# A change to a kernel

A Trainium2 kernel in raw Bass. Each change is traced through the code before it is run; then its result is given, and at the end why.

## The inputs

From the reference program:

~~~python
kernel_name = 'mk_sandwich_d1_jaxref_r4_9d0476'
~~~

The reference program's inputs, by name, type and shape:

~~~text
L0_attn_x: float32 [4, 1024, 256]
L0_attn_W_dq: float32 [64, 256]
L0_attn_W_uq: float32 [256, 64]
L0_attn_W_dkv: float32 [64, 256]
L0_attn_W_uk: float32 [256, 64]
L0_attn_W_uv: float32 [256, 64]
L0_attn_W_o: float32 [256, 256]
L0_ffn_Wg: float32 [256, 8]
L0_ffn_gamma: float32 [8, 256]
L0_ffn_beta: float32 [8, 256]
L0_ffn_W1: float32 [8, 256, 1024]
L0_ffn_b1: float32 [8, 1024]
L0_ffn_W2: float32 [8, 1024, 256]
L0_ffn_b2: float32 [8, 256]
~~~

## The kernel

This version passes the check below. Parts that the changes do not touch are left out, as marked.

~~~python
from contextlib import ExitStack
import numpy as np
import concourse.bass as bass
from concourse import mybir
F32 = mybir.dt.float32
F32R = mybir.dt.float32r
BF16 = mybir.dt.bfloat16
ALU = mybir.AluOpType
ACT = mybir.ActivationFunctionType
AX = mybir.AxisListType
P = 128
B, T, C = 4, 1024, 256
N = B * T
NH, HS, KVL = 16, 16, 64
CT = C // P
CH = 512
NCH = T // CH
TC = CH // P
TB = T // P
GH = 4
NG = NH // GH
KR = 3 * HS
KM = KR + 2
VW = HS + 1
LN_EPS = 1e-5
SCRATCH = "Internal"
def settle(eng, passed):
    eng.sem_inc(passed, 1)
class Store:
    def __init__(self, nc, ctx, tag):
        self.nc, self.ctx, self.tag = nc, ctx, tag
    def sb(self, name, shape, dt=F32):
        return self.ctx.enter_context(self.nc.sbuf_tensor(f"{self.tag}_{name}", shape, dt))
    def ps(self, name, shape, dt=F32):
        return self.ctx.enter_context(self.nc.psum_tensor(f"{self.tag}_{name}", shape, dt))
    def sem(self, name):
        return self.ctx.enter_context(self.nc.semaphore(f"{self.tag}_{name}"))
NSL = NG
E, F = 8, 1024
HALF_W = C * F // P
# ... lines 41 to 54 stand in the diff
    loaded, qg, kg = slots["loaded"][slot], slots["q"][slot], slots["k"][slot]
    qs, ks = (d[n][bass.ds(b + g // NG, 1)].rearrange("o k c t -> (o k) c t") for n in ("qs", "ks"))
    for h in range(GH):
# ... lines 58 to 64 stand in the diff
    sp.dma_start(slots["v"][slot][:], d["vs"][bass.ds(b * NG + g, 1)].rearrange("o p k w -> (o p) k w")
                 ).then_inc(loaded, 16)
def project(nc, d, keep, slots):
    with ExitStack() as ctx:
        s = Store(nc, ctx, "proj")
        ident = keep["ident"]
        wz = s.sb("wz", [P, CT, P])
        wdq = s.sb("wdq", [KVL, C])
        wuqT = s.sb("wuqT", [P, C])
        wuq = s.sb("wuq", [P, CT, KVL])
        wuk = s.sb("wuk", [P, CT, KVL])
        wuv = s.sb("wuv", [P, CT, KVL])
        woT = s.sb("woT", [P, CT, C])
        amat = s.sb("amat", [KVL, KVL])
        kvw = s.sb("kvw", [P, 2, C])
        x = s.sb("x", [P, 2, TC, C])
# ... lines 81 to 91 left out
        rows01 = s.sb("rows01", [2, 2, 2 * T], F32R)
# ... lines 93 to 96 left out
        w_in = s.sem("w_in")
        x_in = [s.sem(f"x_in{u}") for u in range(2)]
        a_made, a_kept, kv_made, kv_kept = (s.sem(n) for n in ("a_made", "a_kept", "kv_made", "kv_kept"))
        stats_done, mv_done, veps_done, rstd_done, xn_done = (
            s.sem(n) for n in ("stats_done", "mv_done", "veps_done", "rstd_done", "xn_done"))
        consts = s.sem("consts")
        xT_made, xT_kept, z_made, z_kept = (s.sem(n) for n in ("xT_made", "xT_kept", "z_made", "z_kept"))
        qk_made, hi_done, lo_done = (s.sem(n) for n in ("qk_made", "hi_done", "lo_done"))
        v_made, v_kept = s.sem("v_made"), s.sem("v_kept")
        rows_made, rows_stored = s.sem("rows_made"), s.sem("rows_stored")
        stored = [s.sem(f"stored{u}") for u in range(2)]
        PER = 16 * (4 + NG)
        NC = B * NCH
        def exists(c):
            return not isinstance(c, int) or c < NC
        with nc.Block() as block:
            @block.sync
            def _(sp):
                for dst, src in ((ident[:], d["ident"]),
                                 (wuq[:], d["wuq"].rearrange("(k p) m -> p k m", p=P)),
                                 (wuk[:], d["wuk"].rearrange("(k p) m -> p k m", p=P)),
                                 (wuv[:], d["wuv"].rearrange("(k p) m -> p k m", p=P)),
# ... lines 119 to 125 stand in the diff
                for k in range(2):
                    sp.dma_start(d["rows01"][k].rearrange("p h t -> p (h t)"), rows01[:, k].bitcast(F32)
                                 ).then_inc(rows_stored, 16)
                def store(b):
                    for u in range(2):
                        c = b * 2 + u
                        cols = slice(u * CH, (u + 1) * CH)
                        for m, name in ((0, "qs"), (2, "ks")):
                            dst = d[name][bass.ds(b, 1)].rearrange("o k (m p) t -> (o k) p m t", p=P)
# ... lines 135 to 139 left out
                        for g in range(NG):
                            vs = d["vs"][bass.ds(b * NG + g, 1)].rearrange("o p k w -> (o p) k w")
                            sp.dma_start(vs[:, u * TC:(u + 1) * TC, :],
                                         v[:, u, :, g * GH:(g + 1) * GH, :].rearrange("p k h w -> p k (h w)")
                                         ).then_inc(stored[u], 16)
                with sp.Fori(0, B - 1) as b:
                    store(b)
# ... lines 147 to 152 stand in the diff
                for u in range(2):
                    sp.wait_ge(stored[u], PER * B + 1)
            @block.gpsimd
            def _(pool):
                def load(c, u):
                    pool.dma_start(x[:, u], d["x"][bass.ds(c * CH, CH), :].rearrange("(k p) c -> p k c", p=P)
                                   ).then_inc(x_in[u], 16)
                def deviation(c, u):
                    pool.wait_ge(mv_done, c * TC + TC)
                    settle(pool, keep["passed"])
                    pool.tensor_scalar(veps[:, u], mv[:, u, :, 1], LN_EPS, None, ALU.add).then_inc(veps_done, 1)
                    pool.wait_ge(veps_done, c + 1)
                    pool.tensor_tensor(rstd[:, u], veps[:, u], mhalf[:], ALU.pow).then_inc(rstd_done, 1)
# ... lines 166 to 172 stand in the diff
                pool.memset(rows01[:, 0].bitcast(F32), 0.0).then_inc(rows_made, 1)
                pool.memset(rows01[:, 1].bitcast(F32), 1.0).then_inc(rows_made, 1)
                with pool.Fori(0, B - 1) as b:
# ... lines 176 to 181 left out
            def _(dve):
                def moments(c, u, n):
                    dve.wait_ge(x_in[u], n * 16)
                    settle(dve, keep["passed"])
                    for t in range(TC):
                        dve.bn_stats(stats[:, u, t], x[:, u, t]).then_inc(stats_done, 1)
                    dve.wait_ge(stats_done, c * TC + TC)
                    settle(dve, keep["passed"])
                    for t in range(TC):
                        dve.bn_aggr(mv[:, u, t], stats[:, u, t]).then_inc(mv_done, 1)
                def normalise(c, u):
                    dve.wait_ge(rstd_done, c + 1)
                    if not (isinstance(c, int) and c < 2):
                        dve.wait_ge(xT_made, c - 1)
                    for t in range(TC):
# ... lines 197 to 202 stand in the diff
                normalise(0, 0)
                dve.wait_ge(a_made, 1)
                dve.tensor_copy(amat[:], psZ[0:KVL, 0:KVL]).then_inc(a_kept, 1)
                normalise(1, 1)
                dve.wait_ge(kv_made, 1)
                dve.tensor_copy(kvw[KVL:P], psQ[KVL:P, 0:2, 0:C]).then_inc(kv_kept, 1)
# ... lines 209 to 223 left out
            def _(act):
                act.nop().then_inc(z_kept, 1)
                act.nop().then_inc(v_kept, 2)
                for u in range(2):
                    act.nop().then_inc(stored[u], 1)
# ... lines 229 to 235 stand in the diff
                        c = b * 2 + u
                        act.wait_ge(z_made, c + 1)
                        act.activation(z[:, u], psZ[:], ACT.Copy).then_inc(z_kept, 1)
# ... lines 239 to 241 left out
                        for m in range(4):
                            act.wait_ge(qk_made, c * 4 + m + 1)
                            act.activation(hi[:, u, m], psQ[:, m], ACT.Copy).then_inc(hi_done, 1)
                            if m % 2 == 1:
                                act.wait_ge(v_made, c * 2 + m // 2 + 1)
                                for t in range(m - 1, m + 1):
                                    act.activation(v[:, u, t, :, 0:HS], psV[:, t % 2].rearrange("p (h w) -> p h w", h=NH),
# ... lines 249 to 253 left out
            def _(pe):
                def turn(c, u):
                    pe.wait_ge(xn_done, c + 1)
                    if not (isinstance(c, int) and c == 0):
                        pe.wait_ge(xT_kept, c)
                    for t in range(TC):
                        for k in range(CT):
# ... lines 261 to 267 stand in the diff
                for k in range(CT):
                    pe.matmul(psQ[KVL:P, 1, 0:C], wuv[:, k], woT[:, k], start=(k == 0), stop=(k == CT - 1))
                pe.wait_ge(a_kept, 1)
                pe.matmul(psQ[KVL:P, 0, 0:C], amat[:], wdq[:], start=True, stop=True).then_inc(kv_made, 1)
                turn(0, 0)
                pe.wait_ge(kv_kept, 1)
                def body(b):
                    for u in range(2):
# ... lines 276 to 278 left out
                        for k in range(CT):
                            ins = pe.matmul(psZ[:], wz[:, k], xnT[:, u, k], start=(k == 0), stop=(k == CT - 1))
                        ins.then_inc(z_made, 1)
                        if exists(c + 1):
                            turn(c + 1, 1 - u)
# ... lines 284 to 296 left out
BLOCKS = [(c, j) for c in range(NCH) for j in range((c + 1) * TC)]
STEPS = [(c, j, p) for c, j in BLOCKS for p in range(2)]
NB, NS = len(BLOCKS), len(STEPS)
NPT = 4
DIAG = [n for n, (c, j) in enumerate(BLOCKS) if j >= c * TC]
def max_units():
# ... lines 303 to 309 left out
    for i in range(2, TB):
        for h in range(GH):
            add((h,), ((i, 0, min(CH, (i + 1) * P), i),))
        if i == 5:
            for e in range(2):
                add((e, e + 2), ((i, CH, 2 * P, 4 + i),))
        if i > 5:
            for h in range(GH):
                add((h,), ((i, CH, (i - 3) * P, 4 + i),))
    return out
UNITS = max_units()
NU = len(UNITS)
HALF = NU // 4 * 2
NBK = 3
# ... lines 324 to 342 stand in the diff
assert JOBS % NBK == 0 and NB % NPT == 0
# ... lines 344 to 350 stand in the diff
        qg, kg, vg, loaded = slots["q"], slots["k"], slots["v"], slots["loaded"]
        pt = s.sb("pt", [P, NPT, GH, CH])
        pm = s.sb("pm", [P, 2, TB + TC, GH])
        nh = s.sb("nh", [P, GH, 2, TB], F32R)
        mt = s.sb("mt", [GH * 2 * TB, P], F32R)
        ot = s.sb("ot", [P, CH])
        sums = s.sb("sums", [P, 2, TC, GH, VW])
        rec = s.sb("rec", [P, 2, TC, GH])
        minus = s.sb("minus", [P, TC, GH])
        onesb = s.sb("onesb", [1, CH], BF16)
        zeros = s.sb("zeros", [P, C])
        raw = s.sb("raw", [P, HALF_W])
        raw_hi = s.sb("raw_hi", [P, HALF_W], F32R)
        blank_rows = NT * XT // (B * NG)
        assert blank_rows % P == 0
        ps_s = [s.ps(f"ps_s{i}", [P, 2, CH]) for i in range(2)]
# ... lines 367 to 373 stand in the diff
        bank_read = [s.sem(f"bank_read{i}") for i in range(NBK)]
        raw_in, split_hi, split_lo, split_out = (s.sem(n) for n in ("raw_in", "split_hi", "split_lo", "split_out"))
        pm_done, nh_hi, nh_done = (s.sem(n) for n in ("pm_done", "nh_hi", "nh_done"))
        def at(b, g, per, more):
            return b * (NG * per) + (g * per + more)
        def ahead(b, g, n):
            return not isinstance(b, int) or b * NG + g + n < B * NG
        first = [("unit", 0, m) for m in range(NU)] + [("unit", 1, m) for m in range(HALF)]
        first[NU + 6:NU + 6] = [("turn", 0, 0), ("turn", 0, 1)]
        def numbered(b):
            out, n = [], len(first)
            for g in range(NG):
                steps = []
                for k in range(NS):
                    here = [j for j in AFTER[k] if ahead(b, g, j[1])]
                    steps.append([(j, n + i) for i, j in enumerate(here)])
                    n += len(here)
                out.append(steps)
            return out, n
        def turns(b, n):
            return b * (JOBS * NG // NBK) + n // NBK
        with nc.Block() as block:
            @block.sync
            def _(sp):
                def max_rows(g, b, n):
                    sp.wait_ge(bank_read[n % NBK], turns(b, n) + 1)
                    slot = g % NSL
                    for h in range(GH):
                        r = 64 * (h % 2) + KR
                        sp.dma_start(qg[slot][r:r + 2, h // 2, :].bitcast(F32).rearrange("k (t q) -> k t q", q=P),
                                     mt[h * 2 * TB:(h + 1) * 2 * TB, :].bitcast(F32)).then_inc(m_in[slot], 16)
# ... lines 405 to 410 stand in the diff
                def fetch_raw(expert, which):
                    if which == 0:
                        sp.dma_start(raw[:].rearrange("p (k f) -> p k f", k=CT),
                                     d["w1"][bass.ds(expert, 1)].rearrange("o (k p) f -> (o p) k f", p=P)).then_inc(raw_in, 16)
                    else:
                        sp.dma_start(raw[:].rearrange("p (k c) -> p k c", c=C),
                                     d["w2"][bass.ds(expert, 1)].rearrange("o (k p) c -> (o p) k c", p=P)).then_inc(raw_in, 16)
                def keep_split(b, g):
                    sp.wait_ge(split_lo, at(b, g, 2, 2))
                    halves = d["ws"][bass.ds(b * (NG // 2) + g // 2, 1), g % 2]
# ... lines 421 to 426 left out
                max_rows(0, 0, first.index(("turn", 0, 0)))
                sp.wait_ge(started, 2)
                def body(b):
                    for g, steps in enumerate(numbered(b)[0]):
                        if ahead(b, g, 3):
                            sp.wait_ge(pv_done, at(b, g, NB, NPT))
                            load_group(sp, d, slots, b, g + 3)
                        if ahead(b, g, 1):
                            max_rows(g + 1, b, turn_job(steps))
                        keep_split(b, g)
# ... lines 437 to 456 stand in the diff
                    pool.wait_ge(y_done, at(b, g, 2, c + 1))
                    half = 1 - c
                    dst = y[:, b * NG + g + c, half * TC:(half + 1) * TC, :].rearrange("p t (h w) -> p t h w", h=GH)
                    got = sums[:, c]
                    pool.tensor_tensor(rec[:, c], got[:, :, :, HS], minus[:], ALU.pow).then_inc(rec_done, 1)
                    pool.wait_ge(rec_done, at(b, g, 2, c + 1))
                    pool.tensor_tensor(dst, got[:, :, :, 0:HS], rec[:, c].unsqueeze(3).to_broadcast([P, TC, GH, HS]),
                                       ALU.mult).then_inc(y_done, 1)
                def clear(b, g, blk):
                    c, j = BLOCKS[blk]
                    off = (j - c * TC) * P
                    square = pt[:, blk % NPT, :, off:off + P]
                    pool.wait_ge(ex_done, at(b, g, NS, 2 * blk + 2 + 2))
                    pool.affine_select(square, square, [[0, GH], [1, P]], ALU.is_ge, 0.0, base=0,
                                       channel_multiplier=-1).then_inc(masked, 1)
                def split(b, g):
                    pool.wait_ge(raw_in, at(b, g, 16, 16))
                    for n in range(2):
                        part = slice(n * HALF_W // 2, (n + 1) * HALF_W // 2)
                        pool.tensor_copy(raw_hi[:, part], raw[:, part]).then_inc(split_hi, 1)
                    for n in range(2):
                        part = slice(n * HALF_W // 2, (n + 1) * HALF_W // 2)
# ... lines 479 to 481 left out
                for b in range(B):
                    steps, after = numbered(b)
                    for g in range(NG):
                        for k, step in enumerate(steps[g]):
                            if k == TB:
                                split(b, g)
                            for what, n in step:
# ... lines 489 to 494 left out
            def _(pe):
                pe.nop().then_inc(pv_done, NPT)
                pe.wait_ge(started, 1)
                pe.matmul(ps_o[:], onesb[:, 0:P], onesb[:], start=True, stop=True)
# ... lines 499 to 531 stand in the diff
                    pe.wait_ge(nh_done, at(b, g, 1, 1))
                    settle(pe, keep["passed"])
                    return pe.transpose(out[0:GH * 2 * TB, 0:P], nh[:].rearrange("p h k t -> p (h k t)").bitcast(F32), ident[:])
                def turn_out(b, g, c, out):
                    pe.wait_ge(ot_done, at(b, g, 2, c + 1))
                    for t in range(TC):
                        ins = pe.transpose(out[:, t * P:(t + 1) * P], ot[:, t * P:(t + 1) * P], ident[:])
# ... lines 539 to 550 stand in the diff
                    slot, out = g % NSL, ps_s[k % 2]
                    if k == 0:
                        pe.wait_ge(m_in[slot], at(b, g // NSL * NSL, 16, 64))
# ... lines 554 to 562 stand in the diff
                    slot = g % NSL
                    if blk in DIAG:
                        pe.wait_ge(masked, at(b, g, len(DIAG), DIAG.index(blk) + 1))
                    else:
                        pe.wait_ge(ex_done, at(b, g, NS, 2 * blk + 2 + 2))
                    if j == 0:
                        pe.wait_ge(ot_done, at(b, g, 2, 1 + c))
                    off = max(0, (j - c * TC) * P)
                    for h in range(GH):
                        ins = pe.matmul(ps_o[32 * h:32 * h + VW, off:CH], vg[slot][:, j, h * VW:(h + 1) * VW],
                                        pt[:, blk % NPT, h, off:CH], start=(j == 0), stop=(j == (c + 1) * TC - 1))
                    ins.then_inc(pv_done, 1)
                jobs(0, 0, [(what, n) for n, what in enumerate(first)])
                def body(b):
                    for g, steps in enumerate(numbered(b)[0]):
                        for k in range(NS):
# ... lines 579 to 593 left out
            def _(act):
                act.nop().then_inc(ex_done, 2)
                act.nop().then_inc(y_done, 2)
                def fill_mt(b, g, half, n, at_b):
                    act.wait_ge(bank_made[n % NBK], turns(at_b, n) + 1)
                    if half == 1:
                        act.nop().then_inc(bank_read[n % NBK], 1)
                        return
                    if not (isinstance(b, int) and b * NG + g == 0):
                        act.wait_ge(m_in[(g - 1) % NSL], at(b, (g - 1) // NSL * NSL, 16, 64))
                    act.activation(mt[:], ps_m[n % NBK][0:GH * 2 * TB, 0:P], ACT.Copy).then_inc(bank_read[n % NBK], 1)
                def keep_out(b, g, c):
                    act.wait_ge(pv_done, at(b, g, NB, NPT + TC * c))
                    act.activation(ot[:], ps_o[:], ACT.Copy).then_inc(ot_done, 1)
                def keep_sums(b, g, c, n):
                    act.wait_ge(bank_made[n % NBK], turns(b, n) + 1)
                    act.wait_ge(y_done, at(b, g, 2, c + 1))
                    got = ps_m[n % NBK][:].rearrange("p (t h w) -> p t h w", t=TC, h=GH)
                    act.activation(sums[:, c], got[:, :, :, 0:VW], ACT.Copy).then_inc(bank_read[n % NBK], 1)
# ... lines 613 to 615 left out
                def body(b):
                    for g, steps in enumerate(numbered(b)[0]):
                        for k, (c, j, p) in enumerate(STEPS):
                            blk = k // 2
                            act.wait_ge(st_made, at(b, g, NS, k + 1))
                            act.wait_ge(pv_done, at(b, g, NB, blk + 1))
                            off = max(0, (j - c * TC) * P)
                            act.activation(pt[:, blk % NPT, 2 * p:2 * p + 2, off:CH], ps_s[k % 2][:, :, off:CH],
                                           ACT.Exp, scale=HS ** -0.5).then_inc(ex_done, 1)
# ... lines 625 to 639 left out
            def _(dve):
                def unit(b, g, m, src):
                    heads, pieces = UNITS[m]
                    _, _, keys, place = pieces[0]
                    h, src = heads[0], src[:, 0:unit_keys(m)]
                    if len(pieces) > 1:
                        return dve.tensor_reduce(pm[:, g % 2, 0:TB + 1:TB, h:h + 3:2],
                                                 src.rearrange("p (s h k) -> p s h k", h=2, k=keys), AX.X, ALU.max)
                    if len(heads) > 1:
                        return dve.tensor_reduce(pm[:, g % 2, place, h:h + 3:2],
                                                 src.rearrange("p (h k) -> p h k", k=keys), AX.X, ALU.max)
                    return dve.tensor_reduce(pm[:, g % 2, place, h:h + 1], src, AX.X, ALU.max)
                def negate(b, g, n, at_b, stage):
                    q = pm[:, g % 2]
                    if stage == 0:
                        for i in range(n - NBK, n):
                            dve.wait_ge(bank_read[i % NBK], turns(at_b, i) + 1)
                        dve.tensor_tensor(q[:, TC:TB], q[:, TC:TB], q[:, TB:TB + TC], ALU.max).then_inc(pm_done, 1)
# ... lines 658 to 666 left out
                def job(b, g, what, n):
                    kind, more, m = what
# ... lines 669 to 671 left out
                    dve.wait_ge(bank_made[bank], turns(b, n) + 1)
                    unit(b, g + more, m, ps_m[bank]).then_inc(bank_read[bank], 1)
# ... lines 674 to 688 left out
K = 2
# ... lines 690 to 694 left out
TILES = N // P
def route(nc, d, keep):
    with ExitStack() as ctx:
        s = Store(nc, ctx, "route")
        ident = keep["ident"]
        y, xf = keep["y"], keep["xf"]
        wgt, slot, base = keep["wgt"], keep["slot"], keep["base"]
# ... lines 702 to 715 left out
        before = s.sb("before", [P, P], BF16)
# ... lines 717 to 724 left out
        which = s.sb("which", [P, K, TB])
        pick = s.sb("pick", [P, K, TB, E])
        taken = s.sb("taken", [P, TB, E], BF16)
        part = s.sb("part", [P, E])
# ... lines 729 to 734 left out
        zeros = s.sb("zeros", [P, C])
# ... lines 736 to 745 left out
        de = s.sb("de", [P, TILES])
# ... lines 747 to 753 left out
        ps_g = s.ps("ps_g", [P, TB, E])
        ps_r = s.ps("ps_r", [P, TB, E])
        ps_n = s.ps("ps_n", [P, E])
# ... lines 757 to 762 stand in the diff
        turned, turn_kept, gated, ranked, weights_in, slots_in, gb_made = (
            s.sem(n) for n in ("turned", "turn_kept", "gated", "ranked", "weights_in", "slots_in", "gb_made"))
        exp_done, scattered, picked, owned, xf_kept, root_done = (
            s.sem(n) for n in ("exp_done", "scattered", "picked", "owned", "xf_kept", "root_done"))
        counting, counted, pad_known, padded, rows_known = (
            s.sem(n) for n in ("counting", "counted", "pad_known", "padded", "rows_known"))
        def tile(buf, b, t):
            return buf[:, bass.ds(b * TB + t, 1), :].rearrange("p o c -> p (o c)")
        def head_tile(b, t):
            return y[:, bass.ds(b * NG + 1, NG), t, :]
        def by_group(buf, t):
            return buf[:, t].rearrange("p (g w) -> p g w", g=NG)
        with nc.Block() as block:
            @block.sync
            def _(sp):
                for dst, src in ((wg[:], d["wg"].rearrange("(k p) e -> p k e", p=P)), (before[:], d["before"]),
# ... lines 779 to 784 stand in the diff
                for e in range(E):
                    row = sp.value_load(pad[0:1, e:e + 1], min_val=e * CAP, max_val=e * CAP + N)
                    sp.dma_start(d["xs"][bass.ds(row, XT), :].rearrange("(k p) c -> p k c", p=P),
                                 zeros[:].unsqueeze(1).to_broadcast([P, XT // P, C])).then_inc(padded, 16)
                sp.wait_ge(padded, 16 * E)
            @block.gpsimd
            def _(pool):
                pool.memset(mhalf[:], -0.5).then_inc(consts, 1)
                pool.memset(ones[:], 1.0).then_inc(consts, 1)
                pool.memset(ones_sq[:], 1.0).then_inc(consts, 1)
                pool.memset(zeros[:], 0.0).then_inc(consts, 1)
                for which, w in enumerate((w1, w2)):
                    for part in range(2):
                        pool.dma_start(w[part][:].bitcast(F32).rearrange("p k f -> p (k f)"), d["ws"][0, which, part]
                                       ).then_inc(keep["w_in0"], 16)
                pool.wait_ge(consts, 4)
# ... lines 801 to 827 left out
                pool.wait_ge(scattered, 16 * K * TILES)
            @block.vector
            def _(dve):
                dve.wait_ge(consts, 3)
                def moments(n, src, call):
                    settle(dve, keep["passed"])
                    for t in range(TB):
                        dve.bn_stats(stats[:, n, t], src(t)).then_inc(stat, 1)
                    dve.wait_ge(stat, call * TB + TB)
                    settle(dve, keep["passed"])
# ... lines 838 to 843 stand in the diff
                                          by_group(yn, t), ALU.add).then_inc(x1_done, 1)
                    dve.wait_ge(x1_done, b * TB + TB)
                def normalise(b, call):
# ... lines 847 to 853 left out
                def pick_experts(b):
                    n = 0
                    def then(ins):
                        nonlocal n
                        n += 1
                        ins.then_inc(step, 1)
                        dve.wait_ge(step, b * STEPS_B + (n + START))
# ... lines 861 to 883 left out
                    dve.tensor_copy(slot[:, :, bass.ds(b * TB, TB)], slot_f[:]).then_inc(slots_in, 1)
# ... lines 885 to 905 left out
                dve.memset(total[:], 0.0).then_inc(step, 1)
                dve.tensor_scalar(efirst[:], ei[:], float(CAP), None, ALU.mult).then_inc(step, 1)
                dve.wait_ge(step, START)
# ... lines 909 to 915 left out
                def then(ins):
                    nonlocal n
                    n += 1
                    ins.then_inc(step, 1)
                    dve.wait_ge(step, n)
# ... lines 921 to 961 left out
            def _(act):
# ... lines 963 to 970 left out
                def keep_batch(b, call):
# ... lines 972 to 982 left out
                    act.activation(xf[:, bass.ds(b * TB, TB), :], xb[:], ACT.Copy).then_inc(xf_kept, 1)
# ... lines 984 to 992 left out
            def _(pe):
# ... lines 994 to 1025 left out
def experts(nc, d, keep):
    with ExitStack() as ctx:
        s = Store(nc, ctx, "moe")
        ident, base, gb = keep["ident"], keep["base"], keep["gb"]
# ... lines 1030 to 1033 left out
        rows = s.sb("rows", [P, 2, C])
# ... lines 1035 to 1043 left out
        w_in, w_used = [keep["w_in0"], s.sem("w_in1")], s.sem("w_used")
        b_in = [s.sem(f"b_in{r}") for r in range(2)]
        rows_in, turned, xg_done, xh_done, xl_done, h_made, hf_done, hh_done, hl_done, up_done, out_made, o_done, stored = (
            s.sem(n) for n in ("rows_in", "turned", "xg_done", "xh_done", "xl_done", "h_made", "hf_done", "hh_done", "hl_done",
                               "up_done", "out_made", "o_done", "stored"))
        b_used = s.sem("b_used")
        pieces = ((0, 0), (0, 1), (1, 0))
# ... lines 1051 to 1060 left out
        with nc.Block() as block:
            @block.sync
            def _(sp):
# ... lines 1064 to 1066 left out
                def fetch(slots):
                    sp.dma_start(rows[:], slots).then_inc(rows_in, 16)
# ... lines 1069 to 1073 left out
                def tile(r, i):
                    ahead = tile_slots(i + 2)
                    sp.wait_ge(turned, i + 2)
                    fetch(ahead)
                    sp.wait_ge(o_done, i * 2 + 4)
                    sp.dma_start(d["ys"][bass.ds(i * XT, XT), :].rearrange("(k p) c -> p k c", p=P), o[:]
                                 ).then_inc(stored, 16)
# ... lines 1081 to 1087 left out
            def _(pool):
# ... lines 1089 to 1108 left out
            def _(pe):
                pe.nop().then_inc(w_used, 2)
                pe.nop().then_inc(up_done, 1)
                def turn(n):
# ... lines 1113 to 1119 left out
                def tile(r, i):
                    pe.wait_ge(xl_done, i + 1)
                    for f in range(FT):
                        pe.wait_ge(hf_done, i * FT + (f + 1))
                        n = 0
                        for k in range(CT):
                            for a, m in pieces:
                                ins = pe.matmul(ps_h[f % NHB][:], w1[r][a][:, k, f * P:(f + 1) * P], xT[m][:, k],
                                                start=(n == 0), stop=(n == 3 * CT - 1))
                                n += 1
                        ins.then_inc(h_made, 1)
                    turn(i + 2)
                    pe.wait_ge(o_done, i * 2 + 2)
                    for f in range(FT):
                        pe.wait_ge(hl_done, i * FT + (f + 1 + NHB))
                        for t in range(XT // P):
                            for a, m in pieces:
                                ins = pe.matmul(ps_o[t][:], hT[a][:, f, t * P:(t + 1) * P], w2[r][m][:, f],
                                                start=(f == 0 and (a, m) == pieces[0]),
                                                stop=(f == FT - 1 and (a, m) == pieces[-1]))
                    ins.then_inc(out_made, 1)
# ... lines 1141 to 1143 left out
                def leave(last):
                    pe.wait_ge(out_made, last)
# ... lines 1146 to 1148 left out
            def _(act):
# ... lines 1150 to 1159 left out
                def tile(r, i):
                    for f in range(FT):
                        act.wait_ge(h_made, i * FT + (f + 1))
                        act.wait_ge(hl_done, i * FT + (f + 1))
                        act.activation(hf[:, f % NHB], ps_h[f % NHB][:], ACT.Relu, bias=b1[r][:, f:f + 1]).then_inc(hf_done, 1)
                    feed(bass.ds(i + 1, 1), i + 2)
# ... lines 1166 to 1170 left out
            def _(dve):
# ... lines 1172 to 1178 left out
                def tile(r, i):
                    for f in range(FT):
                        dve.wait_ge(hf_done, i * FT + (f + 1 + NHB))
                        dve.tensor_copy(hT[0][:, f], hf[:, f % NHB]).then_inc(hh_done, 1)
                        dve.wait_ge(hh_done, i * FT + (f + 1))
                        dve.tensor_tensor(hT[1][:, f], hf[:, f % NHB], hT[0][:, f], ALU.subtract).then_inc(hl_done, 1)
                    feed(i + 2)
                    dve.wait_ge(out_made, i + 1)
                    dve.wait_ge(stored, i * 16 + 1)
                    for t in range(XT // P):
                        dve.tensor_tensor(o[:, t], ps_o[t][:], b2[r][:], ALU.add).then_inc(o_done, 1)
                def leave(last):
                    dve.wait_ge(o_done, last * 2 + 2)
# ... lines 1192 to 1196 left out
def combine(nc, d, keep):
    with ExitStack() as ctx:
        s = Store(nc, ctx, "comb")
        y, xf, wgt, slot = keep["y"], keep["xf"], keep["wgt"], keep["out_slot"]
# ... lines 1201 to 1213 left out
        gathered = [s.sem(f"gathered{q}") for q in range(NQ)]
        consts, w0, w1, w2, st, ag, ve, rt, rs, zd, done, stored = (
            s.sem(n) for n in ("consts", "w0", "w1", "w2", "st", "ag", "ve", "rt", "rs", "zd", "done", "stored"))
        def part(q):
            return range(ENDS[q], ENDS[q + 1])
        with nc.Block() as block:
            @block.gpsimd
            def _(pool):
                pool.memset(mhalf[:], -0.5).then_inc(consts, 1)
                pool.wait_ge(consts, 1)
# ... lines 1224 to 1242 left out
            def _(act):
                for t in range(TILES):
                    act.activation(acc[:, t], xf[:, t], ACT.Identity, scale=wgt[:, 2, t:t + 1]).then_inc(w0, 1)
# ... lines 1246 to 1251 left out
            def _(dve):
                def attention(q):
                    for t in part(q):
# ... lines 1255 to 1257 left out
                        dve.tensor_tensor(z, z, y[:, b * NG + 1:(b + 1) * NG + 1, t % TB, :], ALU.add).then_inc(done, 1)
                for q in range(NQ):
# ... lines 1260 to 1268 left out
                    for t in part(q):
                        dve.wait_ge(w2, t + 1)
                        dve.bn_stats(stats[:, t], acc[:, t]).then_inc(st, 1)
                    for t in part(q):
# ... lines 1273 to 1279 left out
            def _(sp):
                for q in range(NQ):
                    sp.wait_ge(done, ENDS[q + 1])
# ... lines 1283 to 1302 stand in the diff
        keep["base"] = s.sb("base", [P, E + 1], mybir.dt.int32)
        keep["tile_row"] = s.sb("tile_row", [1, NT + 2], mybir.dt.int32)
        keep["gb"] = s.sb("gb", [P, 2, CT, NT + 2])
        with ExitStack() as inner:
            w = Store(nc, inner, "weights")
            keep["w_in0"] = w.sem("in0")
            keep["w1_0"] = [w.sb(f"w1_0{p}", [P, CT, F], F32R) for p in "hl"]
            keep["w2_0"] = [w.sb(f"w2_0{p}", [P, FT, C], F32R) for p in "hl"]
            route(nc, d, keep)
            experts(nc, d, keep)
        combine(nc, d, keep)
def kernel(**inputs):
    import concourse.bacc as bacc
# ... lines 1316 to 1337 stand in the diff
        "etile": (np.arange(E, dtype=np.float32) * (CAP // XT)).reshape(E, 1),
        "gamma": w["gamma"], "beta": w["beta"], "w1": w["W1"], "w2": w["W2"],
        "b1": w["b1"].reshape(E, FT, P).transpose(2, 0, 1), "b2": w["b2"],
# ... lines 1341 to 1343 left out
    for name in _INS:
        arrays[name] = np.ascontiguousarray(arrays[name])
        d[name] = nc.dram_tensor(f"in_{name}", arrays[name].shape, mybir.dt.from_np(arrays[name].dtype),
                                 kind="ExternalInput").ap()
    d["qs"] = nc.dram_tensor("qs", (B, 2, NH * HS, T), F32, kind=SCRATCH).ap()
    d["ks"] = nc.dram_tensor("ks", (B, 2, NH * HS, T), F32, kind=SCRATCH).ap()
    d["vs"] = nc.dram_tensor("vs", (B * NG, P, TB, GH * VW), F32, kind=SCRATCH).ap()
    d["ws"] = nc.dram_tensor("ws", (E, 2, 2, P, HALF_W), F32, kind=SCRATCH).ap()
    d["rows01"] = nc.dram_tensor("rows01", (2, 2, 2, T), F32, kind=SCRATCH).ap()
    d["xs"] = nc.dram_tensor("xs", (E * CAP, C), F32, kind=SCRATCH).ap()
# ... lines 1354 to 1358 left out
~~~

## The check

Each version is built for the chip and then run in the instruction-level simulator with its race detector on. The run must end, and the outputs must be finite and agree with the reference within bounds. A version can fail by a data race, a semaphore race, a deadlock, NaN or inf, wrong values, a read of memory that it has not written, or a refusal by the build. The simulator fills memory that was never written with NaN and refuses most reads of bytes that still belong to an earlier tile.

## Change 1, to the kernel above

~~~diff
--- before.py
+++ after.py
@@ -41,14 +41,15 @@
 assert B * NG == 2 * E
 def add_slot(slots, s, g):
     slots["q"].append(s.sb(f"q{g}", [P, 2, T], F32R))
-    slots["k"].append(s.sb(f"k{g}", [P, 2, T], F32R))
+    slots["k"].append(s.sb(f"k{g}", [P, GH, T], F32R))
     slots["v"].append(s.sb(f"v{g}", [P, TB, GH * VW]))
     slots["loaded"].append(s.sem(f"loaded{g}"))
+    slots["init"].append(s.sem(f"init{g}"))
 LOADS = 16 * (4 * GH + 3) // NSL
 ONES = 16 * 2
 def load_ones(sp, d, slots, slot):
     for e in range(2):
-        sp.dma_start(slots["k"][slot][64 * e + KR:64 * e + KM].bitcast(F32), d["rows01"][1]
+        sp.dma_start(slots["k"][slot][64 * e + KR:64 * e + KM, e::2, :].bitcast(F32), d["rows01"][1]
                      ).then_inc(slots["loaded"][slot], 16)
 def load_group(sp, d, slots, b, g):
     slot = g % NSL
@@ -58,7 +59,7 @@
         head = g % NG * GH + h
         r, c = 64 * (h % 2), slice(head * HS, (head + 1) * HS)
         for dst, src in ((qg[r:r + HS, h // 2, :], qs[0, c]), (qg[r + HS:r + KR, h // 2, :], qs[:, c]),
-                         (kg[r:r + 2 * HS, h // 2, :], ks[:, c]), (kg[r + 2 * HS:r + KR, h // 2, :], ks[0, c])):
+                         (kg[r:r + 2 * HS, h, :], ks[:, c]), (kg[r + 2 * HS:r + KR, h, :], ks[0, c])):
             sp.dma_start(dst.bitcast(F32), src).then_inc(loaded, 16)
     for e in range(2):
         sp.dma_start(qg[64 * e + KR:64 * e + KM].bitcast(F32), d["rows01"][0]).then_inc(loaded, 16)
@@ -119,7 +120,7 @@
                                  (woT[:], d["woT"].rearrange("(k p) m -> p k m", p=P)),
                                  (wdq[:], d["wdq"]),
                                  (wz[:], d["wz"].rearrange("(k p) m -> p k m", p=P)),
-                                 (wuqT[0:KVL], d["wuqT"]), (keep["pick"][:], d["pick"]),
+                                 (wuqT[0:KVL], d["wuqT"]), (keep["identb"][:], d["identb"]),
                                  (keep["future"][:], d["future"])):
                     sp.dma_start(dst, src).then_inc(w_in, 16)
                 sp.wait_ge(rows_made, 2)
@@ -147,6 +148,7 @@
                 sp.wait_ge(rows_stored, 32)
                 for u in range(2):
                     sp.wait_ge(stored[u], PER + 1)
+                sp.wait_ge(slots["init"][0], 1)
                 load_ones(sp, d, slots, 0)
                 load_group(sp, d, slots, 0, 0)
                 store(B - 1)
@@ -166,7 +168,8 @@
                 load(0, 0)
                 load(1, 1)
                 for n, (dst, value) in enumerate(((mhalf[:], -0.5), (kvw[0:KVL], 0.0), (wuqT[KVL:P], 0.0),
-                                                  (v[:, :, :, :, HS:VW], 1.0))):
+                                                  (v[:, :, :, :, HS:VW], 1.0),
+                                                  (slots["q"][0][:].bitcast(F32), 0.0))):
                     pool.memset(dst, value).then_inc(consts, 1)
                     pool.wait_ge(consts, n + 1)
                 deviation(0, 0)
@@ -197,6 +200,7 @@
                         ins = dve.tensor_scalar(xn[:, u, t], x[:, u, t], mv[:, u, t, 0:1], rstd[:, u, t:t + 1],
                                                 ALU.subtract, ALU.mult)
                     ins.then_inc(xn_done, 1)
+                dve.memset(slots["k"][0][:].bitcast(F32), 0.0).then_inc(slots["init"][0], 1)
                 dve.nop().then_inc(lo_done, 4)
                 moments(0, 0, 1)
                 moments(1, 1, 1)
@@ -229,7 +233,7 @@
                 def keep_xT(c, u):
                     act.wait_ge(xT_made, c + 1)
                     act.activation(xnT[:, u], psX[:], ACT.Copy).then_inc(xT_kept, 1)
-                act.wait_ge(consts, 4)
+                act.wait_ge(consts, 5)
                 keep_xT(0, 0)
                 def body(b):
                     for u in range(2):
@@ -261,7 +265,7 @@
                             ins = pe.transpose(psX[:, k, t * P:(t + 1) * P], xn[:, u, t, k * P:(k + 1) * P], ident[:])
                     ins.then_inc(xT_made, 1)
                 pe.wait_ge(w_in, 16 * 10)
-                pe.wait_ge(consts, 4)
+                pe.wait_ge(consts, 5)
                 for k in range(CT):
                     ins = pe.matmul(psZ[0:KVL, 0:KVL], wuq[:, k], wuk[:, k], start=(k == 0), stop=(k == CT - 1))
                 ins.then_inc(a_made, 1)
@@ -324,19 +328,28 @@
 def unit_keys(m):
     heads, pieces = UNITS[m]
     return len(heads) * sum(keys for _, _, keys, _ in pieces)
+MATMUL, VALUES, SWITCH, MASK = 0.235 / CH, 0.44 / CH, 0.2, 0.125
+def past(k):
+    c, j, _ = STEPS[k]
+    return max(0, (j - c * TC) * P)
 def bank_jobs():
-    work = [("unit", 1, m) for m in range(HALF, NU, 2)] + [("unit", 2, m) for m in range(0, HALF, 2)]
-    cost = [2 * unit_keys(m) + 128 for _, _, m in work]
-    width = [CH - max(0, (j - c * TC) * P) + 96 for c, j, _ in STEPS]
+    work = [("unit", 1, m) for m in range(HALF, NU)] + [("unit", 2, m) for m in range(HALF)]
+    cost = [unit_keys(m) * MATMUL + len(UNITS[m][0]) * MASK * any(k0 + keys == (i + 1) * P for i, k0, keys, _ in UNITS[m][1])
+            for _, _, m in work]
+    taken = [2 * (CH - past(k)) * MATMUL for k in range(NS)]
+    for k in range(1, NS, 4):
+        taken[k] += SWITCH + sum((CH - past(2 * (blk % NB))) * VALUES for blk in (k // 2 - 2, k // 2 - 1))
+    even = (sum(taken) + sum(cost)) / NS
+    room = [max(0, even - t) for t in taken]
     out, step, done = [[] for _ in STEPS], 0, 0
-    for (kind, more, m), c in zip(work, cost):
-        while step < NS - 1 and (done + c / 2) / sum(cost) > sum(width[:step + 1]) / sum(width):
+    for job, c in zip(work, cost):
+        while step < NS - 1 and (done + c / 2) / sum(cost) > sum(room[:step + 1]) / sum(room):
             step += 1
-        out[step] += [(kind, more, m), (kind, more, m + 1)]
+        out[step].append(job)
         done += c
     out[5] += [("out", 0, 0)]
     out[13] += [("out", 0, 1)]
-    out[17] += [("turn", 1, 0), ("turn", 1, 1)]
+    out[16] += [("turn", 1, 0), ("turn", 1, 1)]
     return out
 AFTER = bank_jobs()
 JOBS = sum(len(x) for x in AFTER)
@@ -344,7 +357,7 @@
 def attend(nc, d, keep, slots):
     with ExitStack() as ctx:
         s = Store(nc, ctx, "att")
-        ident, pick, future = keep["ident"], keep["pick"], keep["future"]
+        ident, identb, future = keep["ident"], keep["identb"], keep["future"]
         y = keep["y"]
         for g in range(1, NSL):
             add_slot(slots, s, g)
@@ -367,7 +380,7 @@
         ps_m = [s.ps(f"ps_m{i}", [P, CH]) for i in range(NBK)]
         ps_o = s.ps("ps_o", [P, CH])
         m_in = [s.sem(f"m_in{g}") for g in range(NSL)]
-        started, masked, xf_in, blank = s.sem("started"), s.sem("masked"), s.sem("xf_in"), s.sem("blank")
+        started, masked, blank = s.sem("started"), s.sem("masked"), s.sem("blank")
         st_made, ex_done, pv_done, ot_done, rec_done, y_done = (
             s.sem(n) for n in ("st_made", "ex_done", "pv_done", "ot_done", "rec_done", "y_done"))
         bank_made = [s.sem(f"bank_made{i}") for i in range(NBK)]
@@ -405,6 +418,7 @@
                 def turn_job(steps):
                     return next(n for step in steps for what, n in step if what == ("turn", 1, 0))
                 for g in range(1, NSL):
+                    sp.wait_ge(slots["init"][g], 2)
                     load_ones(sp, d, slots, g)
                     if g < 3:
                         load_group(sp, d, slots, 0, g)
@@ -437,20 +451,18 @@
                         sp.dma_start(d["ys"][bass.ds(b * (NG * blank_rows) + g * blank_rows, blank_rows), :]
                                      .rearrange("(p k) c -> p k c", p=P),
                                      zeros[:].unsqueeze(1).to_broadcast([P, blank_rows // P, C])).then_inc(blank, 16)
-                        if g == 1:
-                            sp.dma_start(keep["xf"][:, bass.ds(b * TB, TB)],
-                                         d["x"][bass.ds(b * T, T), :].rearrange("(k p) c -> p k c", p=P)
-                                         ).then_inc(xf_in, 16)
                 with sp.Fori(0, B - 1) as b:
                     body(b)
                 body(B - 1)
-                sp.wait_ge(xf_in, 16 * B)
                 sp.wait_ge(blank, 16 * B * NG)
             @block.gpsimd
             def _(pool):
                 pool.memset(onesb[:], 1.0).then_inc(started, 1)
                 pool.memset(zeros[:], 0.0).then_inc(started, 1)
                 pool.memset(minus[:], -1.0).then_inc(started, 1)
+                for g in range(1, NSL):
+                    pool.memset(qg[g][:].bitcast(F32), 0.0).then_inc(slots["init"][g], 1)
+                    pool.memset(kg[g][:].bitcast(F32), 0.0).then_inc(slots["init"][g], 1)
                 pool.wait_ge(started, 3)
                 def divide(b, g, c, n):
                     pool.wait_ge(bank_read[n % NBK], turns(b, n) + 1)
@@ -499,33 +511,21 @@
                 def free(b, n):
                     if not (isinstance(b, int) and n < NBK):
                         pe.wait_ge(bank_read[n % NBK], turns(b, n))
-                def units(b, g, m, n):
-                    pieces = UNITS[m][1]
+                def unit(b, g, m, out):
+                    heads, pieces = UNITS[m]
                     slot = g % NSL
                     if m == 0:
                         pe.wait_ge(loaded[slot], at(b, g // NSL * NSL, LOADS, NSL * LOADS + ONES))
-                    at_col, last = 0, [None, None]
+                    end = 0
                     for i, k0, keys, _ in pieces:
-                        for pair in range(len(UNITS[m][0])):
+                        for h in heads:
                             diag = k0 + keys == (i + 1) * P
-                            end = at_col + keys
-                            for e in range(2):
-                                h = UNITS[m + e][0][pair]
-                                rows = slice(64 * e, 64 * e + KM)
-                                if at_col == 0:
-                                    free(b, n + e)
-                                last[e] = pe.matmul(ps_m[(n + e) % NBK][:, at_col:end], qg[slot][rows, h // 2, i * P:(i + 1) * P],
-                                                    kg[slot][rows, h // 2, k0:k0 + keys], start=True, stop=not diag)
+                            ins = pe.matmul(out[:, end:end + keys], qg[slot][:, h // 2, i * P:(i + 1) * P],
+                                            kg[slot][:, h, k0:k0 + keys], start=True, stop=not diag)
+                            end += keys
                             if diag:
-                                for z in range(2):
-                                    for e in range(2):
-                                        rows = slice(64 * e, 64 * e + 64)
-                                        col = end - P + z * (P // 2)
-                                        last[e] = pe.matmul(ps_m[(n + e) % NBK][:, col:col + P // 2], pick[rows, z], future[rows, z],
-                                                            start=False, stop=z == 1)
-                            at_col = end
-                    for e in range(2):
-                        last[e].then_inc(bank_made[(n + e) % NBK], 1)
+                                ins = pe.matmul(out[:, end - P:end], identb[:], future[:], start=False, stop=True)
+                    return ins
                 def max_turn(b, g, half, out):
                     if half == 1:
                         return pe.nop()
@@ -539,12 +539,8 @@
                     return ins
                 def jobs(b, g, todo):
                     for (kind, more, m), n in todo:
-                        if kind == "unit":
-                            if m % 2 == 0:
-                                units(b, g + more, m, n)
-                            continue
                         free(b, n)
-                        do = {"turn": max_turn, "out": turn_out}[kind]
+                        do = {"unit": unit, "turn": max_turn, "out": turn_out}[kind]
                         do(b, g + more, m, ps_m[n % NBK]).then_inc(bank_made[n % NBK], 1)
                 def scores(b, g, k):
                     c, j, p = STEPS[k]
@@ -554,9 +550,8 @@
                     pe.wait_ge(ex_done, at(b, g, NS, k + 1))
                     off = max(0, (j - c * TC) * P)
                     for e in range(2):
-                        rows = slice(64 * e, 64 * e + KM)
-                        ins = pe.matmul(out[:, e, off:CH], kg[slot][rows, p, j * P:(j + 1) * P],
-                                        qg[slot][rows, p, c * CH + off:(c + 1) * CH], start=True, stop=True)
+                        ins = pe.matmul(out[:, e, off:CH], kg[slot][:, 2 * p + e, j * P:(j + 1) * P],
+                                        qg[slot][:, p, c * CH + off:(c + 1) * CH], start=True, stop=True)
                     ins.then_inc(st_made, 1)
                 def values(b, g, blk):
                     c, j = BLOCKS[blk]
@@ -757,6 +752,7 @@
         ps_t = s.ps("ps_t", [1, NT + 2])
         ps_b = s.ps("ps_b", [P, 2, CT, NT + 2])
         c_in, consts = s.sem("c_in"), s.sem("consts")
+        xf_in = s.sem("xf_in")
         stat, aggr, rs, step = s.sem("stat"), s.sem("aggr"), s.sem("rs"), s.sem("step")
         ve_done, yn_done, x1_done, xf_done, xh_done = (
             s.sem(n) for n in ("ve_done", "yn_done", "x1_done", "xf_done", "xh_done"))
@@ -779,6 +775,10 @@
                                  (ei[:], d["ei"]), (ti[:], d["ti"]), (gam[:, 0], d["gamma"]), (gam[:, 1], d["beta"]),
                                  (etile[:], d["etile"])):
                     sp.dma_start(dst, src).then_inc(c_in, 16)
+                for b in range(B):
+                    sp.dma_start(xf[:, b * TB:(b + 1) * TB], d["x"][b * T:(b + 1) * T, :].rearrange("(k p) c -> p k c", p=P)
+                                 ).then_inc(xf_in, 16)
+                    sp.wait_ge(xf_in, b * 16 + 16)
                 sp.wait_ge(consts, 4)
                 sp.wait_ge(pad_known, 1)
                 settle(sp, keep["passed"])
@@ -838,6 +838,7 @@
                     for t in range(TB):
                         dve.bn_aggr(mv[:, n, t], stats[:, n, t]).then_inc(aggr, 1)
                 def residual(b):
+                    dve.wait_ge(xf_in, b * 16 + 16)
                     for t in range(TB):
                         dve.wait_ge(yn_done, b * TB + t + 1)
                         dve.tensor_tensor(head_tile(b, t), tile(xf, b, t).rearrange("p (g w) -> p g w", g=NG),
@@ -1283,20 +1284,20 @@
                     sp.dma_start(d["out"][ENDS[q] * P:ENDS[q + 1] * P, :].rearrange("(k p) c -> p k c", p=P),
                                  zn[:, ENDS[q]:ENDS[q + 1]]).then_inc(stored, 16)
                 sp.wait_ge(stored, 16 * NQ)
-_INS = ["x", "wz", "wdq", "wuqT", "wuq", "wuk", "wuv", "woT", "ident", "pick", "future",
+_INS = ["x", "wz", "wdq", "wuqT", "wuq", "wuk", "wuv", "woT", "ident", "identb", "future",
         "wg", "before", "ei", "ti", "etile", "gamma", "beta", "w1", "w2", "b1", "b2"]
 def build(nc, d):
     with ExitStack() as ctx:
         s = Store(nc, ctx, "keep")
         keep = {"ident": s.sb("ident", [P, P]), "passed": s.sem("passed"),
-                "pick": s.sb("pick", [P, 2, P], BF16), "future": s.sb("future", [P, 2, P // 2], BF16)}
+                "identb": s.sb("identb", [P, P], BF16), "future": s.sb("future", [P, P], BF16)}
         keep["y"] = s.sb("y", [P, B * NG + 1, TB, GH * HS])
-        keep["xf"] = s.sb("xf", [P, TILES, C])
         with ExitStack() as inner:
-            slots = {part: [] for part in ("q", "k", "v", "loaded")}
+            slots = {part: [] for part in ("q", "k", "v", "loaded", "init")}
             add_slot(slots, Store(nc, inner, "slots"), 0)
             project(nc, d, keep, slots)
             attend(nc, d, keep, slots)
+        keep["xf"] = s.sb("xf", [P, TILES, C])
         keep["wgt"] = s.sb("wgt", [P, 3, TILES])
         keep["slot"] = s.sb("slot", [P, K, TILES], mybir.dt.uint32)
         keep["out_slot"] = s.sb("out_slot", [P, K, TILES], mybir.dt.uint32)
@@ -1316,22 +1317,13 @@
     import ml_dtypes
     from concourse.bass_utils import run_bass_kernel_spmd
     w = {k.replace("L0_attn_", "").replace("L0_ffn_", ""): np.asarray(a) for k, a in inputs.items()}
-    half = P // 2
-    pick = np.zeros((half, 2, P), np.float32)
-    future = np.zeros((half, 2, half), np.float32)
-    pick[:, 0, :half] = np.eye(half)
-    future[:, 0] = np.triu(np.full((half, half), -1e30), 1)
-    pick[:half - 1, 1, half:P - 1] = np.eye(half - 1)
-    pick[half - 1, 1, :half] = 1.0
-    future[:, 1] = future[:, 0]
-    future[half - 1, 1] = -1e30
+    future = np.triu(np.full((P, P), -1e30, np.float32), 1)
     arrays = {
         "x": w["x"].reshape(N, C),
         "wz": np.concatenate([w["W_dq"].T, w["W_dkv"].T], axis=1),
         "wdq": w["W_dq"], "wuqT": w["W_uq"].T, "wuq": w["W_uq"], "wuk": w["W_uk"], "wuv": w["W_uv"], "woT": w["W_o"].T,
         "ident": np.eye(P, dtype=np.float32),
-        "pick": np.tile(pick, (2, 1, 1)).astype(ml_dtypes.bfloat16),
-        "future": np.tile(future, (2, 1, 1)).astype(ml_dtypes.bfloat16),
+        "identb": np.eye(P).astype(ml_dtypes.bfloat16), "future": future.astype(ml_dtypes.bfloat16),
         "wg": w["Wg"], "before": np.triu(np.ones((P, P)), 1).astype(ml_dtypes.bfloat16),
         "ei": np.tile(np.arange(E, dtype=np.float32), (P, 1)),
         "ti": np.tile(np.arange(NT + 2, dtype=np.float32), (E, 1)),
~~~

### Trace

1. Hunks in order.
 - `add_slot`: `k{g}` grows from [P,2,T] to [P,GH,T], new semaphore `init{g}`.
 - `load_ones`: destination becomes `[64e+KR:64e+KM, e::2, :]`.
 - `load_group`: K destinations are indexed by `h`.
 - project, sync: `pick` becomes `identb`, new wait on `init[0]`.
 - project, Pool: fifth `consts` memset, on `q[0]`. DVE: memset of `k[0]`. ACT and PE: waits go from 4 to 5.
 - `bank_jobs`: single units, new cost model, turn moved from step 17 to 16.
 - attend: `xf_in` and the `xf` load are removed; Pool memsets slots 1..3; sync waits `init[g] >= 2`.
 - PE: `units` becomes `unit`; `jobs` and `scores` use all 128 rows.
 - route: new `xf_in`, four loads, and a DVE wait in `residual`.
 - build and kernel: `_INS`, `keep`, lifetime of `xf`, host arrays.

2. Space. K grows by 2·1024·4 = 8192 bytes per slot, so 32768 for four slots in attend. `xf` is 32·256·4 = 32768 bytes and is absent from project and attend. The mask constants were 512 + 256 bytes and are now 256 + 256. The attend total does not grow. Project gains 8192 and loses 32768. Route, experts and combine hold `xf` as before.

3. Are all 128 contraction rows defined? Q rows of a slot: head even 0..47, 48..49 from `rows01[0]`, 50..63 only from the memset; head odd 64..111, 112..113, then 114..127 from the memset. K for head h: rows 64(h%2)..+47 from `load_group`, the two ones rows from `load_ones`. For e=0, `0::2` gives heads 0 and 2; for e=1, heads 1 and 3. The shape [2,2,T] matches `rows01[1]`. The other half stays zero because no load touches it. The extra products are finite Q times zero, so each head's sum is unchanged.

4. Is the `q[0]` memset ordered before the DMA into it? Sync waits `init[0] >= 1`, which only DVE's memset of `k[0]` raises. For `q[0]`, Pool runs `pool.memset(dst, value).then_inc(consts, 1)` and `pool.wait_ge(consts, n + 1)`, with n=4 last, and issues the `rows01` memsets later. Sync passes `sp.wait_ge(rows_made, 2)` before the slot loads. That chain carries the completed fifth memset to sync. Closed for both tensors.

5. Slots 1..3. Pool does two memsets per slot, each raising `init[g]`; sync waits for 2 before `load_ones` and the loads. Slot 3 receives its ones here and its group later on the same issuing engine, after the wait. Pool does not wait for sync before these memsets, so no cycle forms. The load count stays 16+3 = 19 DMAs, or 304, equal to NSL·LOADS with LOADS=76; the ones add 32.

6. `w_in`: ident, wuq, wuk, wuv, woT, wdq, wz, wuqT, identb, future make ten, so 160 holds. The raised `consts` waits have five increments behind them.

7. Unit arithmetic. Part of `max_units` is left out. The printed part gives 24+2+8 = 34 units; the DVE forms with places 0 and TB and stride-2 heads fit four more, so NU=38 and HALF=18. Then JOBS = 20+18+2+2 = 42, divisible by 3, as the printed assert needs. The new list covers 18..37 of the next group and 0..17 of the one after, each once.

8. Does the turn at step 16 still follow the last unit of its group? Sum of `taken` is 8.46 + 1.2 + 3.96 = 13.62. Unit costs: 5.965 for the next group's twenty and 5.995 for the following eighteen, 11.96 in all. `even` = 1.066. Cumulative room is 0.596 after step 0, 6.07 after 10, 6.67 after 11, 7.26 after 13, 9.05 after 16 and 13.21 after 23. Unit 37's midpoint is 5.785, at fraction 0.484, so it needs 6.39 and lands in step 11. The turn in step 16 comes after it. Zero-room steps 5, 13, 17 and 21 cause no division fault, since only the total divides.

9. Does the earlier turn starve the negation? By step 16 the units of g+2 reach fraction 9.052/13.206 = 0.685, a cost of 8.20, so 2.23 beyond the first twenty. Midpoints for m=4 and m=5 are 2.09 and 2.39, so five such units precede the turn; formerly twelve did, and `first` has six. Visible stage 0 waits `bank_read` for n-3..n-1. The lines that place the stages are left out. A stage tied to m=5 or later would leave PE waiting for `nh_done`; one tied to the turn or to m up to 4 would not. The printed lines show no such dependence, so this stays a residual risk only.

10. PSUM banks. Each unit now passes `free(b, n)`: job n waits for n//3 reads of bank n%3, raised once per earlier occupant by DVE or by ACT (turn half 1 through its nop). Jobs 0..2 skip it. `unit` returns one last instruction that raises `bank_made`. The Trainium skill on TensorE states that matmuls complete in program order, so one increment covers the bank.

11. Accumulation. For each piece and head: start=True over `end:end+keys`, `end += keys`, then if diagonal `identb`/`future` on `end-P:end` with start=False. Identity transposed times strict upper triangle puts -1e30 where key exceeds query, over the last 128 keys, which is the diagonal block. The next start clears the whole bank's bits, as the Trainium skill's PSUM page says, but only after the previous group closed, and data remain. Column order is piece, head, key, matching `(s h k)`. Maximum width is 512.

12. `scores`: head 2p+e with Q pair p, output [128, 512-off] in its own bank half. The m_in wait at k==0 is for all four max-row DMAs, so the full-height Q read is covered. Units of g+1 finish before the turn whose read lets sync write Q rows 48..49 and 112..113; so no overlap there.

13. pm buffers. Units of g+2 write `pm[:, g%2]` while negation for g+1 uses `(g+1)%2`. Separate halves.

14. `xf` in route. Sync loads batch b, waits `xf_in >= 16b+16`, then issues the next, so one DMA is in flight and counts cannot mix. `residual(b)` waits the same value before `tile(xf, b, t)`. ACT's write of `xf` uses `xb`; the intervening lines are left out, but the printed first use is the residual sum. Sync's extra waits depend only on its own DMAs, and the ones/pad waits follow, so no cycle. The old wait `16 * B` left together with its loads. Names `identb` and `future` exist in `_INS`, `arrays` and `keep`; [P,P] bf16 shapes match.

15. Weighing. No visible fault was reached. The riskiest new access is the 128-row Q and K read; the memsets with `sp.wait_ge(slots["init"][g], 2)` for slots 1..3, and `rows_made` plus `init[0]` for slot 0, close it. The unseen stage placement around the moved turn is the remaining risk, a deadlock if it bites. The forecast is a pass.

Verdict before the run: it passes the check (chance of passing: 77 in 100).

### Result

The version passed the check. It also gave the right result on a Trainium2 chip.

## Why change 1 passed

A near version failed with a semaphore race:

~~~text
SemaphoreRace: DVE (I-6736) waits for semaphore $164 route_xf_in >= 16, which can be met by SP (I-6273) (incremented it to 16) and also by SP (I-6276) (incremented it to 64): on hardware the wait may pass after either.
~~~

From that version to this one:

~~~diff
--- before.py
+++ after.py
@@ -779,4 +779,5 @@
                     sp.dma_start(xf[:, b * TB:(b + 1) * TB], d["x"][b * T:(b + 1) * T, :].rearrange("(k p) c -> p k c", p=P)
                                  ).then_inc(xf_in, 16)
+                    sp.wait_ge(xf_in, b * 16 + 16)
                 sp.wait_ge(consts, 4)
                 sp.wait_ge(pad_known, 1)
@@ -838,6 +839,5 @@
                         dve.bn_aggr(mv[:, n, t], stats[:, n, t]).then_inc(aggr, 1)
                 def residual(b):
-                    if not isinstance(b, int) or b < B:
-                        dve.wait_ge(xf_in, b * 16 + 16)
+                    dve.wait_ge(xf_in, b * 16 + 16)
                     for t in range(TB):
                         dve.wait_ge(yn_done, b * TB + t + 1)
~~~

The easiest place to break was the `xf` load, now in route: four DMAs raise one semaphore, `xf_in`, and DVE in `residual` waits `b * 16 + 16` before it reads batch b. `sp.wait_ge(xf_in, b * 16 + 16)` after each load lets SP issue the next only when the previous one has landed, so 16 can mean only batch 0.

The near version lacked that line. Its message names DVE (I-6736) waiting for 16, which SP (I-6273) or SP (I-6276), the increment shown as reaching 64, could meet. The DMA page of the Trainium skill gives the same rule: DMAs in flight that share a semaphore can fill each other's count, so the wait may pass before the data are complete. The removed guard around DVE's wait is true for every batch in range, so dropping it does not account for the difference.

The other large risk is that Q and K are now read over 128 rows. Rows no load writes are zeroed first. For slot 0, `rows_made` (Pool raises it after its `q[0]` memset) and `slots["init"][0]` order the memsets before the loads. For the other slots it is `sp.wait_ge(slots["init"][g], 2)`. The other head's K rows are zero, so the added products vanish.

The trace in hindsight. The forecast was right. Step 14 decided it: one DMA in flight on `xf_in`, so "counts cannot mix", which is the very race the near version hit. Steps 3 to 5 closed the 128-row reads. One phrase in step 12 is wrong, without effect on the verdict: `ps_s` is [P, 2, CH] in fp32, so each `out[:, e]` of 512 columns is a whole 2 KiB bank, not half of one. Recounted and agreeing: 19 DMAs or 304 per slot, 38 units, 42 jobs, unit costs 5.965 and 5.995, `taken` 13.62, the turn after unit 37, five next-group units before it against twelve formerly.

Step 7 inferred four units from left-out lines, step 9 left open where the negation stages sit, and step 14 passed over lines near `xb`. The pass settles step 9's doubt: no deadlock occurs at the moved turn.

To carry over. When a change has several DMAs raise one semaphore that another engine waits on batch by batch, check that the DMAs of each next batch are ordered after the full count of the batches before it, as by a wait of the issuer, or after the other engine's wait for that count.
